# A change to a kernel

A Trainium2 kernel in raw Bass. Each change is traced through the code before it is run; then its result is given, and at the end why.

## The inputs

The reference program's inputs, by name, type and shape:

~~~text
x: float32 [4, 1024, 256]
ctx_1024: float32 [4, 77, 256]
_lenS2: int32 [4]
L0_attn_ln_w: float32 [256]
L0_attn_ln_b: float32 [256]
L0_attn_Wq: float32 [256, 256]
L0_attn_Wk: float32 [256, 256]
L0_attn_Wv: float32 [256, 512]
L0_attn_conv_q: float32 [256, 4]
L0_attn_conv_k: float32 [256, 4]
L0_attn_conv_v: float32 [512, 4]
L0_attn_Wb: float32 [256, 4]
L0_attn_Wa: float32 [256, 4]
L0_attn_A_log: float32 [4]
L0_attn_dt_bias: float32 [4]
L0_attn_Wg: float32 [256, 512]
L0_attn_norm_w: float32 [128]
L0_attn_Wo: float32 [512, 256]
L0_xattn_Wq: float32 [256, 1024]
L0_xattn_Wk: float32 [256, 1024]
L0_xattn_Wv: float32 [256, 1024]
L0_xattn_Wo: float32 [1024, 256]
L0_xattn_q_norm_w: float32 [64]
L0_xattn_k_norm_w: float32 [64]
L0_ffn_router_w: float32 [8, 256]
L0_ffn_gate_w: float32 [8, 256, 512]
L0_ffn_gate_b: float32 [8, 512]
L0_ffn_up_w: float32 [8, 256, 512]
L0_ffn_up_b: float32 [8, 512]
L0_ffn_down_w: float32 [8, 512, 256]
L0_ffn_down_b: float32 [8, 256]
~~~

## The kernel

This version passes the check below. Parts that the changes do not touch are left out, as marked.

~~~python
from contextlib import ExitStack, contextmanager
import numpy as np
import concourse.bass as bass
from concourse import mybir
P = 128
F32 = mybir.dt.float32
I32 = mybir.dt.int32
ALU = mybir.AluOpType
ACT = mybir.ActivationFunctionType
AX_X = mybir.AxisListType.X
BATCH, SEQ, D = 4, 1024, 256
KD = D // P
TILES = BATCH * SEQ // P
BLK = 4
BT = BLK * P
BLOCKS = TILES // BLK
H, HK, HV, TAPS = 4, 64, 128, 4
DK, DV = H * HK, H * HV
QKV = 2 * DK + DV
CHUNKS = SEQ // P
EPS = 1e-5
NORM_EPS = 1e-6
# ... lines 23 to 28 stand in the diff
C_NM0 = 5 * P
C_LEV = 6 * P
LEVELS = 7
C_BLK = C_LEV + (LEVELS - 1) * P // 2
C_LT = C_BLK + 2
# ... lines 34 to 36 left out
C_N = C_LOW + NE * NE
# ... lines 38 to 60 left out
    def sem(name):
        taken.append(nc.alloc_semaphore(name=name))
        return taken[-1]
# ... lines 64 to 66 left out
def project_stage(nc, a, s):
    with ExitStack() as ctx:
        sb = lambda n, shape: ctx.enter_context(nc.sbuf_tensor(n, shape, F32))
        bank = lambda n: ctx.enter_context(nc.psum_tensor(n, [P, 512], F32))
        sem = ctx.enter_context(stage_semaphores(nc))
# ... lines 72 to 76 left out
        con = sb("con1", [P, C_N])
# ... lines 78 to 84 left out
        eps = sb("eps1", [P, 2])
        zeros = sb("zeros1", [P, NCT, TAPS - 1])
        xin = [sb(f"xin{b}", [P, BLK, D]) for b in range(2)]
        stats = sb("stats1", [P, BLK, 6])
        mv = sb("mv1", [P, BLK, 2])
        rstd = sb("rstd1", [P, BLK])
# ... lines 91 to 114 left out
        sd_done = sem("sd_done")
# ... lines 116 to 129 left out
        ss_done = sem("ss_done")
# ... lines 131 to 144 left out
        def _(sp):
            sp.dma_start(con[:], a["consts"]).then_inc(weights_in, 16)
            for k, w in enumerate((a["L0_attn_Wq"], a["L0_attn_Wk"], a["L0_attn_Wv"])):
                lo = (0, DK, 2 * DK)[k]
# ... lines 149 to 154 left out
            for k, w in enumerate((a["L0_attn_conv_q"], a["L0_attn_conv_k"], a["L0_attn_conv_v"])):
                lo, n = (0, DK // P, 2 * DK // P)[k], w.shape[0] // P
# ... lines 157 to 385 left out
def delta_stage(nc, a, s):
    with ExitStack() as ctx:
        sb = lambda n, shape: ctx.enter_context(nc.sbuf_tensor(n, shape, F32))
        bank = lambda n: ctx.enter_context(nc.psum_tensor(n, [P, 512], F32))
        sem = ctx.enter_context(stage_semaphores(nc))
        G = range(BATCH)
        per = lambda n, shape: [sb(f"{n}{b}", shape) for b in G]
        con = sb("con2", [P, C_N])
        w_o = sb("w_o", [P, H, D])
        norm_w = sb("norm_w", [P, 1])
        eps = sb("eps2", [P, 1])
# ... lines 397 to 418 left out
        stats = per("stats2_", [P, 6])
        mv = per("mv2_", [P, 2])
        rstd = per("rstd2_", [P, 1])
        x1t = per("x1t", [P, D])
        X, Qs, Pm, Am, og, ogT = g_gt, E, Em, Eb, bb, u
        A = [bank(f"psA{b}") for b in G]
        B = [bank(f"psB{b}") for b in G]
# ... lines 426 to 444 left out
        ident = con[:, C_ID:C_ID + P]
        rows = lambda slot: slice(HK * (slot // 2), HK * (slot // 2) + HK)
# ... lines 447 to 640 left out
        def _(act):
            act.wait_ge(weights_in, 48)
            act.wait_ge(set_up, 1 + BATCH)
            with act.Fori(0, CHUNKS) as c:
# ... lines 645 to 677 left out
                for b in G:
                    act.wait_ge(o_done, at(b))
                    act.wait_ge(s_done, at(b))
                    for k in range(H):
                        bk = (A, B)[k // 2][b]
                        q = nc.scalar.activation(og[b][:, k, :], bk[:, (k % 2) * P:(k % 2 + 1) * P], ACT.Square,
                                                 accum_out=ssum[b][:, k:k + 1])
# ... lines 685 to 696 left out
        def _(dve):
            dve.wait_ge(weights_in, 48)
            with dve.Fori(0, CHUNKS) as c:
# ... lines 700 to 740 left out
                for b in G:
# ... lines 742 to 745 left out
                    for k in range(H):
                        bk, h = (A, B)[k // 2][b], head(k)
# ... lines 748 to 761 left out
                for b in G:
                    dve.wait_ge(rs_done, at(b))
                    dve.wait_ge(gx_in[b], c * 32 + 32)
                    for k in range(H):
                        bk, h = (A, B)[k // 2][b], head(k)
# ... lines 767 to 782 left out
                for b in G:
                    dve.wait_ge(sd_done, at(b))
                    nc.vector.reciprocal(rstd[b][:], rstd[b][:]).then_inc(r_done, 1)
                for b in G:
                    dve.wait_ge(r_done, at(b))
                    nc.vector.tensor_scalar(x1t[b][:], x1t[b][:], mv[b][:, 0:1], rstd[b][:, 0:1],
                                            ALU.subtract, ALU.mult).then_inc(x1_done, 1)
def context_stage(nc, a, s):
    with ExitStack() as ctx:
        sb = lambda n, shape: ctx.enter_context(nc.sbuf_tensor(n, shape, F32))
        bank = lambda n: ctx.enter_context(nc.psum_tensor(n, [P, 512], F32))
        sem = ctx.enter_context(stage_semaphores(nc))
        XJ = XW // P
        con = sb("con3", [P, C_N])
        w_k = sb("xw_k", [P, KD, XW])
        w_v = sb("xw_v", [P, KD, XW])
        nw = sb("xnw", [P, 2])
        eps = sb("eps3", [P, 1])
        cx = sb("cx", [P, D])
        cxT = sb("cxT", [P, KD, CTX])
        k_sb = sb("k_sb", [P, XW])
# ... lines 804 to 810 stand in the diff
        madd = sb("madd3", [P, CTX])
        ps_c = bank("ps_c")
        ps_k = [bank(f"ps_k{h}") for h in range(2)]
        ps_v = [bank(f"ps_v{h}") for h in range(2)]
        ps_kT = [bank(f"ps_kT{h}") for h in range(2)]
        (weights_in, ctx_in, set_up, nw_done, cxT_done, cxT_sb, k_done, v_done, k_out, sq_done, ss_done, sd_done,
         r_done, rm_done, len_done, valid_done, m_half, madd_done, k_scaled, kT_done, kT_sb, v_sb_done, stored) = [
            sem(f"c_{n}") for n in
            ("weights_in ctx_in set_up nw_done cxT_done cxT_sb k_done v_done k_out sq_done ss_done sd_done r_done "
             "rm_done len_done valid_done m_half madd_done k_scaled kT_done kT_sb v_sb_done stored").split()]
        block = ctx.enter_context(nc.Block())
        ident = con[:, C_ID:C_ID + P]
        @block.sync
        def _(sp):
            sp.dma_start(con[:], a["consts"]).then_inc(weights_in, 16)
# ... lines 826 to 831 left out
            with sp.Fori(0, BATCH) as b:
# ... lines 833 to 835 left out
                sp.dma_start(ctx_len[:], a["_lenS2"].rearrange("(b a) -> b a", a=1)[bass.ds(b, 1), :]
                             .broadcast_to([P, 1])).then_inc(ctx_in, 16)
                sp.wait_ge(kT_sb, 2 * b + 2)
                sp.dma_start(s["kT"][b], kT[:]).then_inc(stored, 16)
                sp.wait_ge(v_sb_done, 2 * b + 2)
                sp.dma_start(s["v"][b], v_sb[0:CTX, :]).then_inc(stored, 16)
                sp.wait_ge(madd_done, b + 1)
                sp.dma_start(s["madd"][b], madd[:]).then_inc(stored, 16)
            sp.wait_ge(stored, 48 * BATCH)
# ... lines 845 to 850 stand in the diff
            with pe.Fori(0, BATCH) as b:
                pe.wait_ge(ctx_in, b * 32 + 32)
                pe.wait_ge(cxT_sb, b)
                for c in range(KD):
                    mm = pe.transpose(ps_c[:, c * P:c * P + CTX], cx[0:CTX, c * P:(c + 1) * P],
                                      con[0:CTX, C_ID:C_ID + CTX])
# ... lines 857 to 871 left out
                pe.wait_ge(kT_sb, 2 * b)
                for j in range(XJ):
                    mm = pe.transpose(ps_kT[j // 4][:, (j % 4) * P:(j % 4) * P + CTX],
                                      k_sb[0:CTX, j * P:(j + 1) * P], con[0:CTX, C_ID:C_ID + CTX])
# ... lines 876 to 882 stand in the diff
                act.wait_ge(v_done, b)
                nc.scalar.activation(cxT[:], ps_c[:, 0:KD * P].rearrange("p (c j) -> p c j", c=KD)[:, :, 0:CTX],
                                     ACT.Copy).then_inc(cxT_sb, 1)
                act.wait_ge(k_done, b + 1)
                act.wait_ge(kT_done, b)
                act.wait_ge(ss_done, b)
                for h in range(2):
                    nc.scalar.activation(k_sb[0:CTX, h * 512:(h + 1) * 512], ps_k[h][0:CTX, :], ACT.Copy
# ... lines 891 to 895 left out
                for h in range(2):
                    nc.scalar.activation(v_sb[0:CTX, h * 512:(h + 1) * 512], ps_v[h][0:CTX, :], ACT.Copy
                                         ).then_inc(v_sb_done, 1)
                act.wait_ge(ss_done, b + 1)
                nc.scalar.activation(ss[0:CTX, :], ss[0:CTX, :], ACT.Sqrt, bias=eps[0:CTX, 0:1], scale=1.0 / XD
# ... lines 901 to 907 stand in the diff
        def _(dve):
            dve.wait_ge(weights_in, 16 * 7)
            nc.vector.tensor_tensor(nw[:, 0:1], nw[:, 0:1], nw[:, 1:2], ALU.mult).then_inc(nw_done, 1)
            with dve.Fori(0, BATCH) as b:
# ... lines 912 to 914 left out
                nc.vector.tensor_tensor(valid[:], con[:, C_COL:C_COL + 1], len_f[:], ALU.is_lt
                                        ).then_inc(valid_done, 1)
                dve.wait_ge(stored, b * 48)
# ... lines 918 to 924 stand in the diff
                                        ALU.add).then_inc(ss_done, 1)
                dve.wait_ge(sd_done, b + 1)
                nc.vector.reciprocal(ss[0:CTX, :], ss[0:CTX, :]).then_inc(r_done, 1)
                dve.wait_ge(r_done, b + 1)
# ... lines 929 to 932 left out
                v = k_sb[0:CTX, :].rearrange("p (h d) -> p h d", d=XD)
                nc.vector.tensor_tensor(v, v, ss[0:CTX, :].unsqueeze(2).broadcast_to([CTX, XH, XD]), ALU.mult
                                        ).then_inc(k_scaled, 1)
def cross_stage(nc, a, s):
    with ExitStack() as ctx:
        sb = lambda n, shape: ctx.enter_context(nc.sbuf_tensor(n, shape, F32))
        bank = lambda n: ctx.enter_context(nc.psum_tensor(n, [P, 512], F32))
        sem = ctx.enter_context(stage_semaphores(nc))
        T = range(BLK)
# ... lines 942 to 956 stand in the diff
        qT = sb("qT", [P, XJ, BT])
        q2 = [sb(f"q2_{k}", [P, BT]) for k in range(2)]
# ... lines 959 to 997 stand in the diff
            sp.dma_start(w_q[:], a["L0_xattn_Wq"].rearrange("(k p) n -> p k n", p=P)).then_inc(weights_in, 16)
            sp.dma_start(w_o[:], a["L0_xattn_Wo"].rearrange("(k p) n -> p k n", p=P)).then_inc(weights_in, 16)
# ... lines 1000 to 1250 stand in the diff
        sem = ctx.enter_context(stage_semaphores(nc))
        con = sb("con5", [P, C_N])
        lg = sb("lg5", [P, TILES, NE])
        pr = sb("pr", [P, TILES, NE])
# ... lines 1255 to 1274 left out
        loaded, steps, shifted, exped, picked, counted, tot_done, placed = [
# ... lines 1276 to 1303 left out
        def _(dve):
# ... lines 1305 to 1309 left out
            V = nc.vector
# ... lines 1311 to 1335 left out
            for e in range(NE):
                sc = V.tensor_tensor_scan(cum[:, e, :], con[:, C_ONE:C_ONE + TILES], tot[:, :, e], 0.0,
# ... lines 1338 to 1381 left out
def expert_stage(nc, a, s):
    with ExitStack() as ctx:
        sb = lambda n, shape, dt=F32: ctx.enter_context(nc.sbuf_tensor(n, shape, dt))
        bank = lambda n: ctx.enter_context(nc.psum_tensor(n, [P, 512], F32))
        sem = ctx.enter_context(stage_semaphores(nc))
# ... lines 1387 to 1390 left out
        ident = sb("ident6", [P, P])
# ... lines 1392 to 1442 left out
            def store(t):
                q, m, j = t
                row = s["ys"][j]
                sp.wait_ge(o_done[q], m + 1)
                sp.dma_start(row, o[q][:]).then_inc(o_out[q], 16)
# ... lines 1448 to 1564 left out
def combine_stage(nc, a, s, out):
    with ExitStack() as ctx:
        sb = lambda n, shape, dt=F32: ctx.enter_context(nc.sbuf_tensor(n, shape, dt))
        sem = ctx.enter_context(stage_semaphores(nc))
# ... lines 1569 to 1571 left out
        x2 = [sb(f"x2_7{q}", [P, D]) for q in r_]
# ... lines 1573 to 1576 left out
        stats = [sb(f"stats7_{q}", [P, 6]) for q in r_]
        mv = [sb(f"mv7_{q}", [P, 2]) for q in r_]
        rstd = [sb(f"rstd7_{q}", [P, 1]) for q in r_]
        eps = sb("eps7", [P, 1])
        set_up, seen, dseen = sem("f_set_up"), sem("f_seen"), sem("f_dseen")
        x_in, y_in, idx_done, wt_done, a_done, b_done, st_done, mv_done, sd_done, r_done, z_done, z_out = [
# ... lines 1583 to 1622 left out
        def _(dve):
            with dve.Fori(0, TILES // R) as i:
# ... lines 1625 to 1638 left out
                for q in r_:
                    dve.wait_ge(b_done[q], i + 1)
                    nc.vector.bn_stats(stats[q][:], x2[q][:]).then_inc(st_done[q], 1)
                for q in r_:
                    dve.wait_ge(st_done[q], i + 1)
                    nc.vector.sem_inc(dseen, 1)
                    nc.vector.bn_aggr(mv[q][:], stats[q][:]).then_inc(mv_done[q], 1)
                for q in r_:
                    dve.wait_ge(sd_done[q], i + 1)
                    nc.vector.reciprocal(rstd[q][:], rstd[q][:]).then_inc(r_done[q], 1)
                for q in r_:
                    dve.wait_ge(r_done[q], i + 1)
                    dve.wait_ge(z_out[q], i * 16)
                    nc.vector.tensor_scalar(z[q][:], x2[q][:], mv[q][:, 0:1], rstd[q][:, 0:1],
                                            ALU.subtract, ALU.mult).then_inc(z_done[q], 1)
def build(nc, a, out, stages=99):
    dram = lambda n, shape: nc.dram_tensor(n, shape, F32, kind="Internal").ap()
    s = {
# ... lines 1657 to 1663 stand in the diff
        "lg": dram("lg", [TILES, P, NE]),
        "xs": dram("xs", [FT + 1, P, D]),
        "ys": dram("ys", [FT, P, D]),
    }
# ... lines 1668 to 1700 left out
~~~

## The check

Each version is built for the chip and then run in the instruction-level simulator with its race detector on. The run must end, and the outputs must be finite and agree with the reference within bounds. A version can fail by a data race, a semaphore race, a deadlock, NaN or inf, wrong values, a read of memory that it has not written, or a refusal by the build. The simulator fills memory that was never written with NaN and refuses most reads of bytes that still belong to an earlier tile.

## Change 1, to the kernel above

~~~diff
--- before.py
+++ after.py
@@ -23,6 +23,7 @@
 DECAY_FLOOR = -200.0
 XH, XD, CTX = 16, 64, 77
 XW = XH * XD
+KC = CTX + CTX % 2
 NE, FF = 8, 512
 FT = (TILES * P * 2) // P + NE - 1
 C_ID, C_LE, C_GT, C_GE, C_ONE = 0, P, 2 * P, 3 * P, 4 * P
@@ -804,7 +805,7 @@
         k_sq = sb("k_sq", [P, XW])
         v_sb = sb("v_sb", [P, XW])
         ss = sb("ss3", [P, XH])
-        kT = sb("kT3", [P, XJ, CTX])
+        kT = sb("kT3", [P, XJ, KC])
         ctx_len = ctx.enter_context(nc.sbuf_tensor("ctx_len", [P, 1], I32))
         len_f = sb("len_f", [P, 1])
         valid = sb("valid", [P, 1])
@@ -845,6 +846,7 @@
         @block.gpsimd
         def _(pool):
             nc.gpsimd.memset(eps[:], EPS).then_inc(set_up, 1)
+            nc.gpsimd.memset(kT[:, :, CTX:KC], 0.0).then_inc(set_up, 1)
         @block.tensor
         def _(pe):
             pe.wait_ge(weights_in, 16 * 7)
@@ -876,7 +878,7 @@
                 mm.then_inc(kT_done, 1)
         @block.scalar
         def _(act):
-            act.wait_ge(set_up, 1)
+            act.wait_ge(set_up, 2)
             act.wait_ge(nw_done, 1)
             with act.Fori(0, BATCH) as b:
                 act.wait_ge(cxT_done, b + 1)
@@ -901,7 +903,7 @@
                                      ).then_inc(sd_done, 1)
                 act.wait_ge(kT_done, b + 1)
                 for h in range(2):
-                    nc.scalar.activation(kT[:, 4 * h:4 * h + 4, :],
+                    nc.scalar.activation(kT[:, 4 * h:4 * h + 4, 0:CTX],
                                          ps_kT[h][:].rearrange("p (c j) -> p c j", c=4)[:, :, 0:CTX],
                                          ACT.Copy, scale=nw[:, 0:1]).then_inc(kT_sb, 1)
         @block.vector
@@ -918,7 +920,7 @@
                 nc.vector.tensor_scalar(madd[:], con[:, C_IOTA:C_IOTA + CTX], len_f[:, 0:1], None, ALU.is_lt
                                         ).then_inc(m_half, 1)
                 dve.wait_ge(m_half, b + 1)
-                nc.vector.tensor_scalar(madd[:], madd[:], -1.0, 1e9, ALU.add, ALU.mult).then_inc(madd_done, 1)
+                nc.vector.tensor_scalar(madd[:], madd[:], -1.0, 1e30, ALU.add, ALU.mult).then_inc(madd_done, 1)
                 dve.wait_ge(sq_done, b + 1)
                 dve.wait_ge(k_scaled, b)
                 nc.vector.tensor_reduce(ss[0:CTX, :], k_sq[0:CTX, :].rearrange("p (h d) -> p h d", d=XD), AX_X,
@@ -942,15 +944,16 @@
         XJ = XW // P
         per = lambda n, shape: [sb(f"{n}{t}", shape) for t in T]
         x1_v = s["x1"].rearrange("(n t) p d -> n p t d", t=BLK)
-        x2_v = s["x2"]
+        x2_v = s["x2"].rearrange("(n t) p d -> n p t d", t=BLK)
+        lg_v = s["lg"].rearrange("(n t) p e -> n p t e", t=BLK)
         con = sb("con4", [P, C_N])
         w_q = sb("xw_q", [P, KD, XW])
         w_o = sb("xw_o", [P, XJ, D])
         w_r = sb("w_r", [P, KD, NE])
         eps = sb("eps4", [P, 2])
         zeros = sb("zeros4", [P, D])
-        x1b = sb("x1b", [P, BLK, D])
-        kT = sb("kT4", [P, XJ, CTX])
+        x1b = [sb(f"x1b{k}", [P, BLK, D]) for k in range(2)]
+        kT = sb("kT4", [P, XJ, KC])
         v = sb("v4", [P, XW])
         madd = sb("madd4", [P, CTX])
         x1T = sb("x1T", [P, KD, BT])
@@ -959,39 +962,56 @@
         rq = sb("rq", [P, BLK, XH])
         sc = per("sc", [P, XH, CTX])
         mx = per("mx", [P, XH])
+        nb = per("nb", [P, XH])
+        den = per("den", [P, XH])
         aT = per("aT", [P, XH, P])
         on = per("on", [P, XW])
-        onT = per("onT", [P, XJ, P])
-        x2t = per("x2t", [P, D])
-        x2T = per("x2T", [P, KD, P])
-        lg = per("lg", [P, NE])
-        stats = per("stats4_", [P, 6])
-        mv = per("mv4_", [P, 2])
-        rstd = per("rstd4_", [P, 1])
+        onT = [aT[t][:, 0:XJ, :] for t in T]
+        x2t = sb("x2t", [P, BLK, D])
+        x2T = sb("x2T", [P, BLK, KD, P])
+        lg = sb("lg4", [P, BLK, NE])
+        stats = sb("stats4", [P, BLK, 6])
+        mv = sb("mv4", [P, BLK, 2])
+        rstd = sb("rstd4", [P, BLK])
         A = [bank(f"xA{t}") for t in T]
         B = [bank(f"xB{t}") for t in T]
-        J, SS = (A[2], A[3]), B[0]
+        J, SS, XT, LG = (A[2], A[3]), B[0], (B[1], B[2]), B[3]
         weights_in = sem("x_weights_in")
         x1_in = sem("x_x1_in")
         kv_in = sem("x_kv_in")
         zero_out = sem("x_zero_out")
+        x2_out = sem("x_x2_out")
+        lg_out = sem("x_lg_out")
         qp_done = [sem(f"x_qp_done{k}") for k in range(2)]
         q_sb = [sem(f"x_q_sb{k}") for k in range(2)]
         q2_done = [sem(f"x_q2_done{k}") for k in range(2)]
         ss_done = [sem(f"x_ss_done{k}") for k in range(2)]
-        x2_out = [sem(f"x_x2_out{t}") for t in T]
         sc_sb = [sem(f"x_sc_sb{t}") for t in T]
         aT_a = [sem(f"x_aT_a{t}") for t in T]
         aT_b = [sem(f"x_aT_b{t}") for t in T]
-        names = ("set_up x1T_done x1T_sb rq_sd rq_done sc_done masked mx_done shifted exp_done sum_done "
+        names = ("set_up x1T_done x1T_sb rq_sd rq_done sc_done mx_done nb_done exp_done "
                  "rs_done aT_done pv_done on_done onT_done onT_a onT_b wo_done y_done st_done st_seen "
                  "mv_done sd_done r_done x2_done x2T_done x2T_sb lg_done lg_sb").split()
-        (set_up, x1T_done, x1T_sb, rq_sd, rq_done, sc_done, masked, mx_done, shifted, exp_done, sum_done,
+        (set_up, x1T_done, x1T_sb, rq_sd, rq_done, sc_done, mx_done, nb_done, exp_done,
          rs_done, aT_done, pv_done, on_done, onT_done, onT_a, onT_b, wo_done, y_done, st_done, st_seen,
          mv_done, sd_done, r_done, x2_done, x2T_done, x2T_sb, lg_done, lg_sb) = [sem(f"x_{n}") for n in names]
         block = ctx.enter_context(nc.Block())
         ident = con[:, C_ID:C_ID + P]
         HX = XJ // 2
+        at_j = XJ // 2
+        lg_j = at_j + 2
+        def blocks(eng, queries, attend, norm):
+            def pair(i, last):
+                attend(i, 0, i * 2)
+                norm(i * 2)
+                queries(i * 2 + 1, 1, True)
+                attend(i, 1, i * 2 + 1)
+                norm(i * 2 + 1)
+                queries(i * 2 + 2, 0, not last)
+            queries(0, 0, False)
+            with eng.Fori(0, BATCH - 1) as i:
+                pair(i, False)
+            pair(BATCH - 1, True)
         @block.sync
         def _(sp):
             sp.dma_start(con[:], a["consts"]).then_inc(weights_in, 16)
@@ -1000,251 +1020,289 @@
             for c in range(KD):
                 sp.dma_start(w_r[:, c, :], a["L0_ffn_router_w"].rearrange("e (k p) -> p k e", p=P)[:, c, :],
                              allow_slow_non_contiguous=True).then_inc(weights_in, 16)
+            def load_kv(i):
+                sp.dma_start(kT[:], s["kT"][i]).then_inc(kv_in, 16)
+                sp.dma_start(v[0:CTX, :], s["v"][i]).then_inc(kv_in, 16)
+                sp.dma_start(madd[:], s["madd"][i]).then_inc(kv_in, 16)
+            def store(n):
+                sp.wait_ge(x2_done, n * BLK + BLK)
+                sp.dma_start(x2_v[n], x2t[:]).then_inc(x2_out, 16)
+                sp.wait_ge(lg_sb, n + 1)
+                sp.dma_start(lg_v[n], lg[:]).then_inc(lg_out, 16)
+            sp.dma_start(x1b[0][:], x1_v[0]).then_inc(x1_in, 16)
+            load_kv(0)
             sp.wait_ge(set_up, 3)
             sp.dma_start(s["xs"].rearrange("t p d -> p t d"), zeros[:].unsqueeze(1).broadcast_to([P, FT + 1, D])
                          ).then_inc(zero_out, 16)
-            with sp.Fori(0, BATCH) as i:
-                for half in range(2):
-                    n = i * 2 + half
-                    sp.wait_ge(y_done, n * BLK)
-                    sp.dma_start(x1b[:], x1_v[n]).then_inc(x1_in, 16)
-                    if half == 0:
-                        sp.wait_ge(pv_done, n * BLK)
-                        sp.wait_ge(masked, n * BLK)
-                        sp.dma_start(kT[:], s["kT"][i]).then_inc(kv_in, 16)
-                        sp.dma_start(v[0:CTX, :], s["v"][i]).then_inc(kv_in, 16)
-                        sp.dma_start(madd[:], s["madd"][i]).then_inc(kv_in, 16)
+            def pair(i, last):
+                n = i * 2
+                sp.wait_ge(y_done, n * BLK)
+                sp.dma_start(x1b[1][:], x1_v[n + 1]).then_inc(x1_in, 16)
+                store(n)
+                if not last:
+                    sp.wait_ge(y_done, n * BLK + BLK)
+                    sp.dma_start(x1b[0][:], x1_v[n + 2]).then_inc(x1_in, 16)
+                    sp.wait_ge(pv_done, n * BLK + 2 * BLK)
+                    load_kv(i + 1)
+                store(n + 1)
+            with sp.Fori(0, BATCH - 1) as i:
+                pair(i, False)
+            pair(BATCH - 1, True)
             sp.wait_ge(zero_out, 16)
+            sp.wait_ge(x2_out, 16 * BLOCKS)
+            sp.wait_ge(lg_out, 16 * BLOCKS)
         @block.gpsimd
         def _(pool):
             nc.gpsimd.memset(eps[:, 0:1], EPS).then_inc(set_up, 1)
             nc.gpsimd.memset(eps[:, 1:2], XD * EPS).then_inc(set_up, 1)
             nc.gpsimd.memset(zeros[:], 0.0).then_inc(set_up, 1)
-            with pool.Fori(0, BATCH) as i:
-                for half in range(2):
-                    n = i * 2 + half
-                    at = lambda t: n * BLK + t + 1
-                    for j in range(XJ):
-                        pool.wait_ge(q_sb[j % 2], n * HX + j // 2 + 1)
-                        pool.wait_ge(ss_done[j % 2], n * HX + j // 2)
-                        nc.gpsimd.tensor_tensor(q2[j % 2][:], qT[:, j, :], qT[:, j, :], ALU.mult
-                                                ).then_inc(q2_done[j % 2], 1)
-                    pool.wait_ge(kv_in, i * 48 + 48)
-                    for t in T:
-                        pool.wait_ge(sc_sb[t], n * 2 + 2)
-                        nc.gpsimd.tensor_tensor(sc[t][:], sc[t][:], madd[:].unsqueeze(1).broadcast_to([P, XH, CTX]),
-                                                ALU.add).then_inc(masked, 1)
-                    for t in T:
-                        pool.wait_ge(mx_done, at(t))
-                        nc.gpsimd.tensor_tensor(sc[t][:], sc[t][:], mx[t][:].unsqueeze(2).broadcast_to([P, XH, CTX]),
-                                                ALU.subtract).then_inc(shifted, 1)
-                    for t in T:
-                        pool.wait_ge(x2_done, at(t))
-                        pool.dma_start(x2_v[n * BLK + t], x2t[t][:]).then_inc(x2_out[t], 16)
-                    for t in T:
-                        pool.wait_ge(lg_sb, at(t))
-                        pool.dma_start(s["lg"][n * BLK + t], lg[t][:]).then_inc(x2_out[t], 16)
-            for t in T:
-                pool.wait_ge(x2_out[t], 32 * BLOCKS)
+            with pool.Fori(0, BLOCKS) as m:
+                for j in range(XJ):
+                    pool.wait_ge(q_sb[j % 2], m * HX + j // 2 + 1)
+                    pool.wait_ge(ss_done[j % 2], m * HX + j // 2)
+                    nc.gpsimd.tensor_tensor(q2[j % 2][:], qT[:, j, :], qT[:, j, :], ALU.mult
+                                            ).then_inc(q2_done[j % 2], 1)
         @block.tensor
         def _(pe):
             pe.wait_ge(weights_in, 16 * 5)
-            with pe.Fori(0, BATCH) as i:
-                for half in range(2):
-                    n = i * 2 + half
-                    at = lambda t: n * BLK + t + 1
-                    pe.wait_ge(x1_in, n * 16 + 16)
-                    pe.wait_ge(lg_sb, n * BLK)
-                    pe.wait_ge(x2T_sb, n * BLK)
+            def x2_turned(n):
+                pe.wait_ge(x2_done, n * BLK + BLK)
+                for t in T:
                     for c in range(KD):
-                        for t in T:
-                            mm = pe.transpose(A[c][:, t * P:(t + 1) * P], x1b[:, t, c * P:(c + 1) * P], ident)
-                    mm.then_inc(x1T_done, 1)
-                    pe.wait_ge(x1T_sb, n * KD + KD)
-                    def sums(j):
-                        pe.wait_ge(q2_done[j % 2], n * HX + j // 2 + 1)
-                        for t in T:
-                            mm = pe.matmul(SS[:, t * XH + 2 * j:t * XH + 2 * j + 2], q2[j % 2][:, t * P:(t + 1) * P],
-                                           con[:, C_BLK:C_BLK + 2], start=True, stop=True)
-                        mm.then_inc(ss_done[j % 2], 1)
-                    for j in range(XJ):
-                        pe.wait_ge(q_sb[j % 2], n * HX + j // 2)
-                        for c in range(KD):
-                            mm = pe.matmul(J[j % 2][:], w_q[:, c, j * P:(j + 1) * P], x1T[:, c, :],
-                                           start=c == 0, stop=c == KD - 1)
-                        mm.then_inc(qp_done[j % 2], 1)
-                        if j >= 2:
-                            sums(j - 2)
-                    for j in (XJ - 2, XJ - 1):
-                        sums(j)
-                    pe.wait_ge(kv_in, i * 48 + 48)
-                    pe.wait_ge(q_sb[1], n * HX + HX)
-                    pe.wait_ge(rq_sd, n + 1)
+                        lo = (t % 2) * D + c * P
+                        mm = pe.transpose(XT[t // 2][:, lo:lo + P], x2t[:, t, c * P:(c + 1) * P], ident)
+                mm.then_inc(x2T_done, 1)
+            def logits(n):
+                pe.wait_ge(x2T_sb, n * 2 + 2)
+                for t in T:
+                    for c in range(KD):
+                        mm = pe.matmul(LG[:, t * NE:(t + 1) * NE], x2T[:, t, c, :], w_r[:, c, :], start=c == 0,
+                                       stop=c == KD - 1)
+                mm.then_inc(lg_done, 1)
+            def queries(m, b, tail):
+                first, after_last = isinstance(m, int) and m == 0, isinstance(m, int) and m == BLOCKS
+                if after_last:
+                    x2_turned(m - 1)
+                    logits(m - 1)
+                    return
+                pe.wait_ge(x1_in, m * 16 + 16)
+                if not first:
+                    pe.wait_ge(y_done, m * BLK)
+                for c in range(KD):
+                    for t in T:
+                        mm = pe.transpose(A[c][:, t * P:(t + 1) * P], x1b[b][:, t, c * P:(c + 1) * P], ident)
+                mm.then_inc(x1T_done, 1)
+                pe.wait_ge(x1T_sb, m * KD + KD)
+                def sums(j):
+                    pe.wait_ge(q2_done[j % 2], m * HX + j // 2 + 1)
+                    for t in T:
+                        slots = SS[:, t * XH + 8 * (j // 4):t * XH + 8 * (j // 4) + 8].rearrange("p (r a) -> p r a", r=2)
+                        mm = pe.matmul(slots[:, :, j % 4], q2[j % 2][:, t * P:(t + 1) * P],
+                                       con[:, C_BLK:C_BLK + 2], start=True, stop=True)
+                    mm.then_inc(ss_done[j % 2], 1)
+                for j in range(XJ):
+                    if not (first and j < 2):
+                        pe.wait_ge(q_sb[j % 2], m * HX + j // 2)
+                    for c in range(KD):
+                        mm = pe.matmul(J[j % 2][:], w_q[:, c, j * P:(j + 1) * P], x1T[:, c, :],
+                                       start=c == 0, stop=c == KD - 1)
+                    mm.then_inc(qp_done[j % 2], 1)
+                    if j >= 2:
+                        sums(j - 2)
+                    if tail and j == at_j:
+                        x2_turned(m - 1)
+                    if tail and j == lg_j:
+                        logits(m - 1)
+                for j in (XJ - 2, XJ - 1):
+                    sums(j)
+            def attend(i, half, n):
+                at = lambda t: n * BLK + t + 1
+                pe.wait_ge(kv_in, i * 48 + 48)
+                pe.wait_ge(q_sb[1], n * HX + HX)
+                pe.wait_ge(rq_sd, n + 1)
+                pe.wait_ge(lg_sb, n)
+                for g in range(2):
+                    for t in T:
+                        if g:
+                            pe.wait_ge(sc_sb[t], n * 2 + 1)
+                        for tt in range(4):
+                            for r, bk in enumerate((A[t], B[t])):
+                                rows = slice(r * XD, (r + 1) * XD)
+                                mm = pe.matmul(bk[:, tt * KC:(tt + 1) * KC],
+                                               qT[rows, 4 * g + tt, t * P:(t + 1) * P],
+                                               kT[rows, 4 * g + tt, :], start=True, stop=True)
+                        mm.then_inc(sc_done, 1)
+                for g in range(2):
+                    for t in T:
+                        if g:
+                            pe.wait_ge(aT_a[t], n * 2 + 1)
+                            pe.wait_ge(aT_b[t], n * 2 + 1)
+                        else:
+                            pe.wait_ge(exp_done, at(t))
+                        for k in range(8):
+                            bk = (A, B)[k // 4][t]
+                            mm = pe.transpose(bk[0:CTX, (k % 4) * P:(k % 4 + 1) * P], sc[t][:, 8 * g + k, :],
+                                              ident)
+                        mm.then_inc(aT_done, 1)
+                for t in T:
+                    pe.wait_ge(aT_a[t], n * 2 + 2)
+                    pe.wait_ge(aT_b[t], n * 2 + 2)
                     for g in range(2):
-                        for t in T:
-                            if g:
-                                pe.wait_ge(sc_sb[t], n * 2 + 1)
-                            for tt in range(4):
-                                for r, bk in enumerate((A[t], B[t])):
-                                    rows = slice(r * XD, (r + 1) * XD)
-                                    mm = pe.matmul(bk[:, tt * CTX:(tt + 1) * CTX],
-                                                   qT[rows, 4 * g + tt, t * P:(t + 1) * P],
-                                                   kT[rows, 4 * g + tt, :], start=True, stop=True)
-                            mm.then_inc(sc_done, 1)
-                    for g in range(2):
-                        for t in T:
-                            if g:
-                                pe.wait_ge(aT_a[t], n * 2 + 1)
-                                pe.wait_ge(aT_b[t], n * 2 + 1)
-                            else:
-                                pe.wait_ge(exp_done, at(t))
-                            for k in range(8):
-                                bk = (A, B)[k // 4][t]
-                                mm = pe.transpose(bk[0:CTX, (k % 4) * P:(k % 4 + 1) * P], sc[t][:, 8 * g + k, :],
-                                                  ident)
-                            mm.then_inc(aT_done, 1)
-                    for t in T:
-                        pe.wait_ge(aT_a[t], n * 2 + 2)
-                        pe.wait_ge(aT_b[t], n * 2 + 2)
-                        for g in range(2):
-                            for tt in range(4):
-                                for r in range(2):
-                                    h = 8 * g + 2 * tt + r
-                                    mm = pe.matmul((A, B)[g][t][:, (2 * tt + r) * XD:(2 * tt + r + 1) * XD],
-                                                   aT[t][0:CTX, 8 * g + 4 * r + tt, :], v[0:CTX, h * XD:(h + 1) * XD],
-                                                   start=True, stop=True)
-                        mm.then_inc(pv_done, 1)
-                    for t in T:
-                        pe.wait_ge(on_done, at(t))
-                        for k in range(XJ):
-                            bk = (A, B)[k // 4][t]
-                            mm = pe.transpose(bk[:, (k % 4) * P:(k % 4 + 1) * P], on[t][:, k * P:(k + 1) * P], ident)
-                        mm.then_inc(onT_done, 1)
-                    for t in T:
-                        pe.wait_ge(onT_a, at(t))
-                        pe.wait_ge(onT_b, at(t))
-                        for k in range(XJ):
-                            mm = pe.matmul(A[t][:, 0:D], onT[t][:, k, :], w_o[:, k, :], start=k == 0,
-                                           stop=k == XJ - 1)
-                        mm.then_inc(wo_done, 1)
-                    for t in T:
-                        pe.wait_ge(x2_done, at(t))
-                        for c in range(KD):
-                            mm = pe.transpose(B[t][:, c * P:(c + 1) * P], x2t[t][:, c * P:(c + 1) * P], ident)
-                        mm.then_inc(x2T_done, 1)
-                    for t in T:
-                        pe.wait_ge(x2T_sb, at(t))
-                        for c in range(KD):
-                            mm = pe.matmul(A[t][:, 0:NE], x2T[t][:, c, :], w_r[:, c, :], start=c == 0,
-                                           stop=c == KD - 1)
-                        mm.then_inc(lg_done, 1)
+                        for tt in range(4):
+                            for r in range(2):
+                                h = 8 * g + 2 * tt + r
+                                mm = pe.matmul((A, B)[g][t][:, (2 * tt + r) * XD:(2 * tt + r + 1) * XD],
+                                               aT[t][0:CTX, 8 * g + 4 * r + tt, :], v[0:CTX, h * XD:(h + 1) * XD],
+                                               start=True, stop=True)
+                    mm.then_inc(pv_done, 1)
+                for t in T:
+                    pe.wait_ge(on_done, at(t))
+                    for k in range(XJ):
+                        bk = (A, B)[k // 4][t]
+                        mm = pe.transpose(bk[:, (k % 4) * P:(k % 4 + 1) * P], on[t][:, k * P:(k + 1) * P], ident)
+                    mm.then_inc(onT_done, 1)
+                for t in T:
+                    pe.wait_ge(onT_a, at(t))
+                    pe.wait_ge(onT_b, at(t))
+                    for k in range(XJ):
+                        mm = pe.matmul(A[t][:, 0:D], onT[t][:, k, :], w_o[:, k, :], start=k == 0,
+                                       stop=k == XJ - 1)
+                    mm.then_inc(wo_done, 1)
+            blocks(pe, queries, attend, lambda n: None)
         @block.scalar
         def _(act):
             act.wait_ge(set_up, 3)
-            with act.Fori(0, BATCH) as i:
-                for half in range(2):
-                    n = i * 2 + half
-                    at = lambda t: n * BLK + t + 1
-                    act.wait_ge(x1T_done, n + 1)
+            def queries(m, b, tail):
+                after_last = isinstance(m, int) and m == BLOCKS
+                def x2_out_of_psum(n):
+                    act.wait_ge(x2T_done, n + 1)
+                    for k in range(2):
+                        nc.scalar.activation(x2T[:, 2 * k:2 * k + 2], XT[k][:].rearrange("p (t c j) -> p t c j", c=KD,
+                                                                                        j=P),
+                                             ACT.Copy).then_inc(x2T_sb, 1)
+                if not after_last:
+                    act.wait_ge(x1T_done, m + 1)
                     for c in range(KD):
                         nc.scalar.activation(x1T[:, c, :], A[c][:], ACT.Copy).then_inc(x1T_sb, 1)
-                    for j in range(XJ):
-                        act.wait_ge(qp_done[j % 2], n * HX + j // 2 + 1)
-                        nc.scalar.activation(qT[:, j, :], J[j % 2][:], ACT.Copy).then_inc(q_sb[j % 2], 1)
-                    act.wait_ge(ss_done[0], n * HX + HX)
-                    act.wait_ge(ss_done[1], n * HX + HX)
-                    act.wait_ge(sc_sb[BLK - 1], n * 2)
-                    nc.scalar.activation(rq[:], SS[:, 0:BLK * XH].rearrange("p (t h) -> p t h", t=BLK), ACT.Sqrt,
-                                         bias=eps[:, 1:2]).then_inc(rq_sd, 1)
-                    for t in T:
-                        act.wait_ge(shifted, at(t))
-                        nc.scalar.activation(sc[t][:], sc[t][:], ACT.Exp).then_inc(exp_done, 1)
-                    for g in range(2):
-                        for t in T:
-                            act.wait_ge(aT_done, n * BLK * 2 + g * BLK + t + 1)
-                            nc.scalar.activation(aT[t][0:CTX, 8 * g:8 * g + 4, :],
-                                                 A[t][0:CTX, :].rearrange("p (k j) -> p k j", k=4), ACT.Copy
-                                                 ).then_inc(aT_a[t], 1)
-                    for t in T:
-                        act.wait_ge(onT_done, at(t))
-                        nc.scalar.activation(onT[t][:, 0:4, :], A[t][:].rearrange("p (k j) -> p k j", k=4), ACT.Copy
-                                             ).then_inc(onT_a, 1)
-                    for t in T:
-                        act.wait_ge(mv_done, at(t))
-                        nc.scalar.activation(rstd[t][:], mv[t][:, 1:2], ACT.Sqrt, bias=eps[:, 0:1]
-                                             ).then_inc(sd_done, 1)
-                    for t in T:
-                        act.wait_ge(x2T_done, at(t))
-                        nc.scalar.activation(x2T[t][:], B[t][:, 0:D].rearrange("p (c j) -> p c j", c=KD), ACT.Copy
-                                             ).then_inc(x2T_sb, 1)
+                if tail or after_last:
+                    act.wait_ge(mv_done, m * BLK)
+                    nc.scalar.activation(rstd[:], mv[:, :, 1], ACT.Sqrt, bias=eps[:, 0:1]).then_inc(sd_done, 1)
+                if after_last:
+                    x2_out_of_psum(m - 1)
+                    return
+                for j in range(XJ):
+                    act.wait_ge(qp_done[j % 2], m * HX + j // 2 + 1)
+                    nc.scalar.activation(qT[:, j, :], J[j % 2][:], ACT.Copy).then_inc(q_sb[j % 2], 1)
+                    if tail and j == at_j:
+                        x2_out_of_psum(m - 1)
+                act.wait_ge(ss_done[0], m * HX + HX)
+                act.wait_ge(ss_done[1], m * HX + HX)
+                nc.scalar.activation(rq[:], SS[:, 0:BLK * XH].rearrange("p (t h) -> p t h", t=BLK), ACT.Sqrt,
+                                     bias=eps[:, 1:2]).then_inc(rq_sd, 1)
+            def attend(i, half, n):
+                at = lambda t: n * BLK + t + 1
+                def weights(t):
+                    act.wait_ge(nb_done, at(t))
+                    for k in range(XH):
+                        e = nc.scalar.activation(sc[t][:, k, :], sc[t][:, k, :], ACT.Exp, bias=nb[t][:, k:k + 1],
+                                                 scale=rq[:, t, k:k + 1], accum_out=den[t][:, k:k + 1])
+                    e.then_inc(exp_done, 1)
+                def out_of_psum(g, t):
+                    act.wait_ge(aT_done, n * BLK * 2 + g * BLK + t + 1)
+                    nc.scalar.activation(aT[t][0:CTX, 8 * g:8 * g + 4, :],
+                                         A[t][0:CTX, :].rearrange("p (k j) -> p k j", k=4), ACT.Copy
+                                         ).then_inc(aT_a[t], 1)
+                weights(0)
+                for t in range(1, BLK):
+                    weights(t)
+                    out_of_psum(0, t - 1)
+                out_of_psum(0, BLK - 1)
+                for t in T:
+                    out_of_psum(1, t)
+                for t in T:
+                    act.wait_ge(onT_done, at(t))
+                    nc.scalar.activation(onT[t][:, 0:4, :], A[t][:].rearrange("p (k j) -> p k j", k=4), ACT.Copy
+                                         ).then_inc(onT_a, 1)
+            blocks(act, queries, attend, lambda n: None)
         @block.vector
         def _(dve):
-            with dve.Fori(0, BATCH) as i:
-                for half in range(2):
-                    n = i * 2 + half
-                    at = lambda t: n * BLK + t + 1
-                    dve.wait_ge(rq_sd, n + 1)
-                    nc.vector.reciprocal(rq[:], rq[:]).then_inc(rq_done, 1)
-                    dve.wait_ge(rq_done, n + 1)
-                    for g in range(2):
-                        for t in T:
-                            dve.wait_ge(sc_done, n * BLK * 2 + g * BLK + t + 1)
-                            for r, bk in enumerate((A[t], B[t])):
-                                q = rq[:, t, 8 * g:8 * g + 8].rearrange("p (a r) -> p r a", r=2)[:, r, :]
-                                m = nc.vector.tensor_tensor(sc[t][:, 8 * g + 4 * r:8 * g + 4 * r + 4, :],
-                                                            bk[:, 0:4 * CTX].rearrange("p (a c) -> p a c", c=CTX),
-                                                            q.unsqueeze(2).broadcast_to([P, 4, CTX]), ALU.mult)
-                            m.then_inc(sc_sb[t], 1)
+            def queries(m, b, tail):
+                after_last = isinstance(m, int) and m == BLOCKS
+                if tail or after_last:
+                    if not (isinstance(m, int) and m == 1):
+                        dve.wait_ge(lg_out, m * 16 - 16)
+                    dve.wait_ge(lg_done, m)
+                    nc.vector.tensor_copy(lg[:], LG[:, 0:BLK * NE].rearrange("p (t e) -> p t e", e=NE)
+                                          ).then_inc(lg_sb, 1)
+                if after_last:
+                    return
+                dve.wait_ge(rq_sd, m + 1)
+                nc.vector.reciprocal(rq[:], rq[:]).then_inc(rq_done, 1)
+            def attend(i, half, n):
+                at = lambda t: n * BLK + t + 1
+                dve.wait_ge(rq_done, n + 1)
+                dve.wait_ge(kv_in, i * 48 + 48)
+                for g in range(2):
                     for t in T:
-                        dve.wait_ge(masked, at(t))
-                        nc.vector.tensor_reduce(mx[t][:], sc[t][:], AX_X, ALU.max).then_inc(mx_done, 1)
+                        dve.wait_ge(sc_done, n * BLK * 2 + g * BLK + t + 1)
+                        for r, bk in enumerate((A[t], B[t])):
+                            m = nc.vector.tensor_tensor(sc[t][:, 8 * g + 4 * r:8 * g + 4 * r + 4, :],
+                                                        bk[:, 0:4 * KC].rearrange("p (a c) -> p a c",
+                                                                                 c=KC)[:, :, 0:CTX],
+                                                        madd[:].unsqueeze(1).broadcast_to([P, 4, CTX]), ALU.add)
+                        m.then_inc(sc_sb[t], 1)
+                        if g:
+                            dve.wait_ge(sc_sb[t], n * 2 + 2)
+                            nc.vector.tensor_reduce(mx[t][:], sc[t][:], AX_X, ALU.max).then_inc(mx_done, 1)
+                            dve.wait_ge(mx_done, at(t))
+                            nc.vector.scalar_tensor_tensor(nb[t][:], mx[t][:], -1.0, rq[:, t, :],
+                                                           ALU.mult, ALU.mult).then_inc(nb_done, 1)
+                for g in range(2):
                     for t in T:
-                        dve.wait_ge(exp_done, at(t))
-                        nc.vector.tensor_reduce(mx[t][:], sc[t][:], AX_X, ALU.add).then_inc(sum_done, 1)
-                    for t in T:
-                        dve.wait_ge(sum_done, at(t))
-                        nc.vector.reciprocal(mx[t][:], mx[t][:]).then_inc(rs_done, 1)
-                    for g in range(2):
-                        for t in T:
-                            dve.wait_ge(aT_done, n * BLK * 2 + g * BLK + t + 1)
-                            nc.vector.tensor_copy(aT[t][0:CTX, 8 * g + 4:8 * g + 8, :],
-                                                  B[t][0:CTX, :].rearrange("p (k j) -> p k j", k=4)
-                                                  ).then_inc(aT_b[t], 1)
-                    for t in T:
-                        dve.wait_ge(pv_done, at(t))
-                        dve.wait_ge(rs_done, at(t))
-                        for g, bk in enumerate((A[t], B[t])):
-                            w = mx[t][:, 8 * g:8 * g + 8].rearrange("p (r a) -> p a r", r=2)
-                            m = nc.vector.tensor_tensor(
-                                on[t][:, g * 512:(g + 1) * 512].rearrange("p (a r d) -> p a r d", r=2, d=XD),
-                                bk[:].rearrange("p (a r d) -> p a r d", r=2, d=XD),
-                                w.unsqueeze(3).broadcast_to([P, 4, 2, XD]), ALU.mult)
-                        m.then_inc(on_done, 1)
-                    for t in T:
-                        dve.wait_ge(onT_done, at(t))
-                        nc.vector.tensor_copy(onT[t][:, 4:8, :], B[t][:].rearrange("p (k j) -> p k j", k=4)
-                                              ).then_inc(onT_b, 1)
-                    for t in T:
-                        dve.wait_ge(wo_done, at(t))
-                        dve.wait_ge(x2_out[t], n * 32)
-                        nc.vector.tensor_tensor(x2t[t][:], x1b[:, t, :], A[t][:, 0:D], ALU.add).then_inc(y_done, 1)
-                    for t in T:
-                        dve.wait_ge(y_done, at(t))
-                        nc.vector.bn_stats(stats[t][:], x2t[t][:]).then_inc(st_done, 1)
-                    for t in T:
-                        dve.wait_ge(st_done, at(t))
-                        nc.vector.sem_inc(st_seen, 1)
-                        nc.vector.bn_aggr(mv[t][:], stats[t][:]).then_inc(mv_done, 1)
-                    for t in T:
-                        dve.wait_ge(sd_done, at(t))
-                        nc.vector.reciprocal(rstd[t][:], rstd[t][:]).then_inc(r_done, 1)
-                    for t in T:
-                        dve.wait_ge(r_done, at(t))
-                        nc.vector.tensor_scalar(x2t[t][:], x2t[t][:], mv[t][:, 0:1], rstd[t][:, 0:1],
-                                                ALU.subtract, ALU.mult).then_inc(x2_done, 1)
-                    for t in T:
-                        dve.wait_ge(lg_done, at(t))
-                        nc.vector.tensor_copy(lg[t][:], A[t][:, 0:NE]).then_inc(lg_sb, 1)
+                        dve.wait_ge(aT_done, n * BLK * 2 + g * BLK + t + 1)
+                        nc.vector.tensor_copy(aT[t][0:CTX, 8 * g + 4:8 * g + 8, :],
+                                              B[t][0:CTX, :].rearrange("p (k j) -> p k j", k=4)
+                                              ).then_inc(aT_b[t], 1)
+                for t in T:
+                    dve.wait_ge(exp_done, at(t))
+                    nc.vector.reciprocal(den[t][:], den[t][:]).then_inc(rs_done, 1)
+                for t in T:
+                    dve.wait_ge(pv_done, at(t))
+                    dve.wait_ge(rs_done, at(t))
+                    for g, bk in enumerate((A[t], B[t])):
+                        w = den[t][:, 8 * g:8 * g + 8].rearrange("p (r a) -> p a r", r=2)
+                        m = nc.vector.tensor_tensor(
+                            on[t][:, g * 512:(g + 1) * 512].rearrange("p (a r d) -> p a r d", r=2, d=XD),
+                            bk[:].rearrange("p (a r d) -> p a r d", r=2, d=XD),
+                            w.unsqueeze(3).broadcast_to([P, 4, 2, XD]), ALU.mult)
+                    m.then_inc(on_done, 1)
+                for t in T:
+                    dve.wait_ge(onT_done, at(t))
+                    nc.vector.tensor_copy(onT[t][:, 4:8, :], B[t][:].rearrange("p (k j) -> p k j", k=4)
+                                          ).then_inc(onT_b, 1)
+                dve.wait_ge(x2_out, n * 16)
+                dve.wait_ge(x2T_done, n)
+                for t in T:
+                    dve.wait_ge(wo_done, at(t))
+                    nc.vector.tensor_tensor(x2t[:, t, :], x1b[half][:, t, :], A[t][:, 0:D], ALU.add
+                                            ).then_inc(y_done, 1)
+            def norm(n):
+                at = lambda t: n * BLK + t + 1
+                for t in T:
+                    dve.wait_ge(y_done, at(t))
+                    nc.vector.bn_stats(stats[:, t, :], x2t[:, t, :]).then_inc(st_done, 1)
+                dve.wait_ge(st_done, at(BLK - 1))
+                dve.wait_ge(sd_done, n)
+                nc.vector.sem_inc(st_seen, 1)
+                for t in T:
+                    nc.vector.bn_aggr(mv[:, t, :], stats[:, t, :]).then_inc(mv_done, 1)
+                dve.wait_ge(sd_done, n + 1)
+                nc.vector.reciprocal(rstd[:], rstd[:]).then_inc(r_done, 1)
+                dve.wait_ge(r_done, n + 1)
+                for t in T:
+                    nc.vector.tensor_scalar(x2t[:, t, :], x2t[:, t, :], mv[:, t, 0:1], rstd[:, t:t + 1],
+                                            ALU.subtract, ALU.mult).then_inc(x2_done, 1)
+            blocks(dve, queries, attend, norm)
 def route_stage(nc, a, s):
     with ExitStack() as ctx:
         sb = lambda n, shape, dt=F32: ctx.enter_context(nc.sbuf_tensor(n, shape, dt))
@@ -1657,7 +1715,7 @@
         "qkvg": dram("qkvg", [TILES, P, QKV + DV]),
         "gb": dram("gb", [TILES, P, 2 * H]),
         "x1": dram("x1", [TILES, P, D]),
-        "kT": dram("kT", [BATCH, P, XW // P, CTX]),
+        "kT": dram("kT", [BATCH, P, XW // P, KC]),
         "v": dram("v", [BATCH, CTX, XW]),
         "madd": dram("madd", [BATCH, P, CTX]),
         "x2": dram("x2", [TILES, P, D]),
~~~

### Trace

1. Hunks, in order.
- `KC = CTX + CTX % 2` gives 78.
- Context `kT` becomes [P, XJ, 78]. Pool clears column 77, ACT waits `set_up` 2, and the copy writes `0:CTX`.
- The mask constant goes from 1e9 to 1e30.
- Cross stage buffers: `x1b` doubles; `x2t`, `x2T`, `lg`, `stats`, `mv` and `rstd` merge into one tile each; `nb` and `den` are new; `onT` aliases `aT`.
- Banks: `XT=(B[1],B[2])`, `LG=B[3]`. Semaphores: `x2_out` and `lg_out` become single; `nb_done` is new; `masked`, `shifted` and `sum_done` go.
- `blocks` pipelines queries, attend and norm over pairs.
- SP loads ahead and stores. Pool keeps only the squares. PE, ACT and DVE are rewritten.
- DRAM `kT` is widened to KC.

2. Pad column. Who writes `kT[:, :, 77]` before the store? Pool's memset increments `set_up`; ACT waits 2 before any `kT_sb`, and SP stores after `kT_sb`. The store therefore follows the memset. Scores take 4*78 = 312 columns, within 512, and DVE reads `[:, :, 0:CTX]`.

3. Slot order. `sums(j)` writes slot 8*(j//4) + 4*r + j%4. The score copy writes `8*g+4*r` plus tt, with g = j//4 and tt = j%4. For j=5, r=1 both give 13. So `rq[:, t, k]` belongs to `sc[t][:, k, :]`.

4. Arithmetic. exp(rq*(s+madd) - rq*max) equals the former softmax for unmasked columns. A masked value is about -1e30*rq; rq is at most 1/sqrt(64*1e-5), about 40, so it stays finite and exp gives 0. A fully masked row would cancel badly, but the lengths are not printed. `den` is written by `accum_out`, one column per head, before `exp_done`; DVE takes its reciprocal after `exp_done`, and `on` waits `rs_done`.

5. PSUM reuse. Before scores of block n, PE waits `q_sb[1]` n*4+4 (J free), `rq_sd` n+1 (SS free), and `lg_sb` n (LG free and, through `x2T_sb`, XT free). `x1T_sb` frees A[0] and A[1]. In `queries(m)`, `y_done` m*4 frees every A bank, and the earlier `onT_b` waits free the B banks. The g=0 transposes wait `exp_done`, which follows both score reads. No bank is left shared between engines.

6. Alias `onT` on `aT`. ACT and DVE write `onT[t]` after `onT_done`, issued after PE's pv matmuls, and PE completes matmuls in order. The next `aT` writes wait `aT_done` of n+1, after the wo matmuls. The alias holds.

7. Small tiles. `stats` and `mv` rewrites in `norm(n)`: `bn_stats` of n follows the waits on `sd_done` n and `r_done` n from the previous norm, so the old aggregation is finished; ACT's read of `mv` is covered by `dve.wait_ge(sd_done, n)`. `x2t` of n is written after `x2_out` n*16 and `x2T_done` n. `lg` is written after `lg_out` m*16-16: 0 for m=1, 16 for m=2. `nb[t]` and `rq` are rewritten only after ACT's exps, through `exp_done`.

8. Deadlock walk at m=1. PE does the x1 transposes; ACT copies, then waits `mv_done` 4, which DVE's `norm(0)` gives; `sd_done` 1 lets DVE finish `x2_done` 4. PE at j=4 turns x2, ACT copies it after its own j=4 copy, and PE at j=6 makes logits. DVE then copies `lg` and waits `rq_sd` 2. At the end, m=8 is a plain int, and the `after_last` branches run: ACT waits `mv_done` 32, PE `x2_done` 32, SP `lg_sb` 8. No cycle appears.

9. `kv_in`. Three loads share it, waited at i*48+48, a total. `load_kv(i+1)` waits `pv_done` n*4+8, after PE and DVE passed their waits for pair i and read `kT`, `v` and `madd`. The sets never overlap in flight.

10. `x1_in`: can two loads be in flight together? In the steady state, take the load of block 2 (n=0). It follows `store(0)`, which waits `lg_sb` 1. That came from PE's `queries(1)`, past `pe.wait_ge(x1_in, 32)`. So block 1 has landed. The load of block 3 follows `store(1)`, waiting `lg_sb` 2, hence PE past `x1_in` 48. One load at a time there.

11. The first pair has no earlier `store`. SP issues `sp.dma_start(x1b[0][:], x1_v[0]).then_inc(x1_in, 16)`, then `load_kv(0)`, waits `set_up` 3 (Pool memsets only), issues the zero fill, and enters `pair` with i=0. `sp.wait_ge(y_done, n * BLK)` is a wait for 0 and passes. Then `sp.dma_start(x1b[1][:], x1_v[n + 1]).then_inc(x1_in, 16)` is issued. Nothing makes SP wait for block 0's load.

12. PE's first wait is `pe.wait_ge(x1_in, m * 16 + 16)` with m=0, that is 16. Its other waits up to there concern `weights_in` only. Both x1 loads raise `x1_in`, up to 32. The Trainium skill (DMA: Bandwidth & Descriptors) says a DMA's increment is a sum of separate per-engine completions, and that with two DMAs in flight on one semaphore the later one's early completions can fill the count for the earlier. So 16 may be, say, 13 parts of block 0 and 3 of block 1, while some partitions of `x1b[0]` have not landed. Being on one queue does not help: the same page says completion is not FIFO per issuing engine. The former code issued each load after `y_done` n*4 and had at most one in flight.

13. Remaining sharing: `x2_out` for block n+1 is issued after `x2_done`, which follows DVE's wait for the earlier store. `lg_out` likewise follows `lg_sb`, whose copy waited (m-1)*16; `lg_out` never has two in flight. `weights_in` is waited at 80, all five DMAs.

14. Weighing. Space shrinks through the alias (16 KiB gone against about 4 KiB added), operand shapes are legal as far as printed, and no deadlock was found. The one fault is the `x1_in` wait of 16, which increments of two unordered DMAs can meet; the possible early read of `x1b[0]` is its consequence. It does not depend on data, since the two issues have no wait between them on any schedule. The forecast is that the detector reports a semaphore race at this wait.

Verdict before the run: it fails with a semaphore race (chance of passing: 17 in 100).

### Result

The version failed with a semaphore race.

~~~text
SemaphoreRace: PE (I-3571) waits for semaphore $101 x_x1_in >= 16, which can be met by SP (I-3429) (incremented it to 16) and also by SP (I-3451) (incremented it to 32): on hardware the wait may pass after either.
~~~

## Trying a fix

Steps 11 and 12 found it: SP (I-3429) is the `x1b[0]` load, SP (I-3451) the first `x1b[1]` load, and PE (I-3571) waits `x_x1_in` >= 16. The second issue needs to follow the first completion; only SP's start lacks that order.

~~~diff
--- before.py
+++ after.py
@@ -1035,4 +1035,5 @@
             sp.dma_start(s["xs"].rearrange("t p d -> p t d"), zeros[:].unsqueeze(1).broadcast_to([P, FT + 1, D])
                          ).then_inc(zero_out, 16)
+            sp.wait_ge(x1_in, 16)
             def pair(i, last):
                 n = i * 2
~~~

SP issues the block 1 load only after all 16 increments of block 0, so the increment to 32 is ordered after those PE counts. Later loads follow `store`, whose `lg_sb` wait puts PE past the preceding `x1_in` count. The new wait needs only a load already issued, so it closes no cycle, and it adds no space. The risk is a second fault in the large rewrite. Chance of passing: 82 in 100.

The patched version passed the check.

The pass confirms that no race remains at PE's first `x1_in` wait, and no second fault showed on this check; the patched version was not run on a chip. The patch cures the fault: block 1's load cannot be issued before block 0's has landed. It gives up the overlap of those two loads, once, at the start. The steady-state prefetch stays. The other hunks were tested only together.

## Why change 1 failed

The message names two increments that can meet PE's wait. The Trainium skill (DMA: Bandwidth & Descriptors) gives the rule behind it: each engine's completion adds separately, so parts of both DMAs can sum to 16. A chip could therefore be harmed: PE may transpose `x1b[0]` with partitions not yet landed (not run).

In the kernel before the change one shared `x1_in` was safe, because every load after the first waited for `y_done` of the block before.

The trace in hindsight. The forecast before the change's run was right. Steps 11 and 12 decided it: the wait for 0 in the first trip, and a threshold of 16 under two loads. Two slips in step 1 change nothing. "Pool keeps only the squares" is false, since the three memsets that raise `set_up` stay. "`x2_out` and `lg_out` become single" is false for `lg_out`, which is new; formerly both stores raised `x2_out[t]`. Two phrases on the fault are too strong as well. Step 12's "PE's first wait" is its first on `x1_in`, since the wait on `weights_in` comes before it. Step 14's "no wait between them" is false, since the waits for `set_up` 3 and for `y_done` 0 stand between the two issues; neither waits for block 0's load, so the forecast holds. Step 10's steady-state order recounts correctly (`lg_sb` 1 after `x1_in` 32, `lg_sb` 2 after 48), so one wait before the loop was enough. The pass of the patched version settles for the check the doubts on banks, the alias, `kv_in` and deadlock. Step 4's fully masked row rests on lengths that are not printed; the pass shows only that the test's inputs do not upset it.

To carry over. When a change adds a prefetch into a second buffer, run the prologue and first trip by hand: if the waits there are missing, are for 0 or concern something else, check whether two DMAs on one semaphore can be in flight under a wait for only the first one's count. The later DMA's increment is safe when it is ordered after that wait, or after the increments that the wait counts, as in the patch.
